# A change to a kernel

A Trainium2 kernel in raw Bass. Each change is traced through the code before it is run; then its result is given, and at the end why.

## The inputs

From the reference program:

~~~python
kernel_name = 'mk_hybrid_d2_jaxref_r8_948e2f'
~~~

The reference program's inputs, by name, type and shape:

~~~text
L0_attn_a_x: float32 [2, 1024, 128]
L0_attn_a_query_proj: float32 [16, 64, 128]
L0_attn_a_key_proj: float32 [128, 64]
L0_attn_a_value_proj: float32 [128, 64]
L0_attn_a_output_proj: float32 [128, 16, 64]
L0_attn_b_w_q: float32 [16, 64, 128]
L0_attn_b_w_k: float32 [16, 64, 128]
L0_attn_b_w_v: float32 [16, 64, 128]
L0_attn_b_w_o: float32 [128, 1024]
L0_ffn_weight: float32 [128, 128]
L0_ffn_bias: float32 [128]
L1_attn_a_Wq: float32 [128, 16, 64]
L1_attn_a_Wkv_down: float32 [128, 32]
L1_attn_a_Wk_up: float32 [32, 16, 64]
L1_attn_a_Wv_up: float32 [32, 16, 64]
L1_attn_a_Wout: float32 [16, 64, 128]
L1_attn_b_Q_w: float32 [16, 128, 64]
L1_attn_b_Q_b: float32 [16, 64]
L1_attn_b_K_w: float32 [16, 128, 64]
L1_attn_b_K_b: float32 [16, 64]
L1_attn_b_V_w: float32 [16, 128, 64]
L1_attn_b_V_b: float32 [16, 64]
L1_attn_b_O_w: float32 [16, 64, 128]
L1_attn_b_O_b: float32 [128]
L1_ffn_router: float32 [128, 8]
L1_ffn_experts_gate: float32 [8, 128, 64]
L1_ffn_experts_up: float32 [8, 128, 64]
L1_ffn_experts_down: float32 [8, 64, 128]
L1_ffn_shared_gate: float32 [128, 128]
L1_ffn_shared_up: float32 [128, 128]
L1_ffn_shared_down: float32 [128, 128]
~~~

## The kernel

This version passes the check below. Parts that the changes do not touch are left out, as marked.

~~~python
import numpy as np
import concourse.bass as bass
from concourse import mybir
from contextlib import ExitStack, contextmanager
F32 = mybir.dt.float32
F32R = mybir.dt.float32r
I32 = mybir.dt.int32
BF16 = mybir.dt.bfloat16
ALU = mybir.AluOpType
ACT = mybir.ActivationFunctionType
AX = mybir.AxisListType
B, S, D = 2, 1024, 128
# ... lines 13 to 37 left out
def phase(nc):
    semaphores = []
    with ExitStack() as ctx:
        def sem(name):
            semaphores.append(nc.alloc_semaphore(name=name))
# ... lines 43 to 217 left out
        for one in step:
            link(one(), behind=len(parts) - 1)
    link.settle()
    for one in last:
        one().then_inc(ready, 1)
def norm_phase(nc, m, a, dram, first):
    tag, linear = "n2", True
    with phase(nc) as (ctx, new_sem):
# ... lines 226 to 238 left out
        at, latent_weights = 0, []
        for width in (D, LATENT, LATENT, D):
            latent_weights.append(flat_p[:, at:at + H * width].rearrange("p (h c) -> p h c", c=width))
# ... lines 242 to 259 left out
        def _(pe):
            def turn(g):
# ... lines 262 to 275 left out
            if linear:
                for pair in groups[::2]:
                    for g in (pair, pair + 1):
                        pe.wait_ge(quantised, g - first + 1)
                        turn(g)
# ... lines 281 to 290 left out
            for g in groups:
                pe.wait_ge(normed[g % 2], normed_by(int(linear), g))
                turn(g)
# ... lines 294 to 369 left out
def attention_phase(nc, m, a, tag, dram, after, causal, biased=False, shared=False):
    with phase(nc) as (ctx, new_sem):
# ... lines 372 to 391 left out
        ITEMS = PAIRS * B
        QT = S // P
        steps = [(s, k) for s in range(2) for k in range((s + 1) * TPG if causal else QT)]
        NS = len(steps)
        unit_steps = [[j for j, (s, _) in enumerate(steps) if s == half] for half in range(2)]
        chunks = []
        for t in range(QT):
            keys = (t + 1) * P if causal else S
            for part, lo in enumerate(range(0, keys, BANK)):
                chunks.append((t, part, lo, min(lo + BANK, keys)))
        split_max = [any(part for t, part, _, _ in chunks if t // TPG == s) for s in range(2)]
        last_chunk = [max(c for c, (t, _, _, _) in enumerate(chunks) if t // TPG == s) for s in range(2)]
        TOTAL = ITEMS * NS
# ... lines 405 to 422 left out
        uses = [(i * NS + at, kind, i, part) for i in range(ITEMS) for (kind, part), at in when.items()]
        if shared:
            uses += [(at, kind, b, part) for kind, b, part, at in
                     (("k", 0, 0, -20), ("k", 0, 1, -19), ("v", 0, 0, -18), ("k", 1, 0, -17), ("k", 1, 1, -16),
                      ("v", 1, 0, -14))]
        uses.sort()
        use_of = {(kind, i, part): n for n, (_, kind, i, part) in enumerate(uses)}
        uses_at = {}
        for n, (g, kind, i, part) in enumerate(uses):
            uses_at.setdefault(g, []).append((n, kind, i, part))
        EARLY_USES = sum(g < 0 for g, *_ in uses)
        def small_of(n):
            return mix if n < EARLY_USES and n % 2 else small
        FIRST = uses[0][0]
        LAST = uses[-1][0] + 1
        BEGIN = FIRST - FIRST % 2
        rounds = [(kind, i, part) for _, kind, i, part in uses if kind in "qk"]
# ... lines 440 to 444 left out
        def sums_until(g):
            return sum(1 for x in range(min(g, TOTAL - 1) + 1) if step(x)[2] > 0)
        sums_done = []
        for g in range(TOTAL):
            sums_done.append((sums_done[-1] if sums_done else 0) + (step(g)[2] > 0))
        ring_slot = [n - 1 for n in sums_done]
        step_of_ring = [g for g in range(TOTAL) if step(g)[2] > 0]
# ... lines 452 to 461 left out
        def _(pe):
            def scores(g):
                i, s, k, lo = step(g)
                if g >= 2:
                    pe.wait_ge(exped, g - 1)
                else:
                    pe.wait_ge(maxed, EARLY)
                if g == first_step(i, s):
                    pe.wait_ge(small_out, use_of["top", i, s] + 1)
                out, width = score[g % 2], BANK - lo
                diagonal = causal and k >= s * TPG
                for head, rows in enumerate(HEADS):
                    nc.tensor.matmul(out[:, head, 0:width], a.k[rows, key_slot(i, 3), k * P:(k + 1) * P],
                                     a.q[rows, i % 3, s * BANK + lo:(s + 1) * BANK], start=True, stop=False)
                for head, rows in enumerate(HEADS):
                    last = nc.tensor.matmul(out[:, head, 0:width], a.pick[rows, :], a.max_row[rows, s, lo:BANK],
                                            start=False, stop=not diagonal)
                if diagonal:
                    for half in range(2):
                        for head, rows in enumerate(HEADS):
                            last = nc.tensor.matmul(out[:, head, half * HD:(half + 1) * HD], a.causal[rows, half, :],
                                                    a.shifted_ident[rows, 0, 0:HD], start=False, stop=half == 1)
                last.then_inc(scored, 1)
            def chunk(c):
# ... lines 486 to 488 left out
                elif c >= 3:
                    pe.wait_ge(maxed, c - 2)
                if part == 0 and t % TPG == 0:
# ... lines 492 to 494 left out
                    elif i < B:
# ... lines 496 to 522 left out
            def use_small(n, kind, i, part):
                small = small_of(n)
                if n >= EARLY_USES:
                    pe.wait_ge(small_out, n)
                elif n >= 2:
                    pe.wait_ge(small_out, n - 1)
                if kind in "qk":
                    weights = w.q[:, i // B, :] if kind == "q" else w.k[:, 0 if shared else i // B, :]
                    at = i % B * S + part * BANK
                    last = nc.tensor.matmul(small, weights, m.xn_t[:, at:at + BANK], start=True, stop=True)
                elif kind == "v":
                    width = HD if shared else P
                    for t in range(BANK // width):
                        at = i % B * S + part * BANK + t * P
                        last = nc.tensor.matmul(small[:, t * width:(t + 1) * width], m.xn_t[:, at:at + P],
                                                w.v[:, 0 if shared else i // B, :], start=True, stop=True)
                elif kind == "top":
                    pe.wait_ge(max_ready, unit(i, part) + 1)
                    last = nc.tensor.transpose(small[:, 0:P], a.neg_max[:, part, 0, :], m.ident[:])
                elif kind == "total":
                    pe.wait_ge(summed, sums_done[end_step(i, part) - 1])
                    for head, rows in enumerate(HEADS):
                        last = nc.tensor.matmul(small[rows, :], a.ones[:], a.sums[:, unit(i, part) % 2, head, :],
                                                start=True, stop=True)
                else:
                    pe.wait_ge(normed, unit(i, part) + 1)
                    with_bias = biased and i // B == 0
                    if with_bias:
                        nc.tensor.matmul(small, m.ones_row[:], a.y_bias[:], start=True, stop=False)
                    for t in range(TPG):
                        last = nc.tensor.matmul(small[:, t * P:(t + 1) * P], a.mixed[:, t * P:(t + 1) * P],
                                                w.o[:, i // B, :], start=not with_bias,
                                                stop=not with_bias or t == TPG - 1)
                last.then_inc(small_mm, 1)
# ... lines 557 to 562 left out
            for g in range(BEGIN, LAST, 2):
                if 0 <= g + LEAD < TOTAL:
                    chunk(g + LEAD)
                for one in (g, g + 1):
                    if 0 <= one < TOTAL:
                        scores(one)
                if 0 <= g + 1 + LEAD < TOTAL:
                    chunk(g + 1 + LEAD)
                for use in uses_at.get(g, ()):
                    use_small(*use)
                for one in (g, g + 1):
                    if 0 <= one - LAG < TOTAL:
                        mix_step(one - LAG)
                for use in uses_at.get(g + 1, ()):
                    use_small(*use)
        @block.scalar
        def _(act):
            def exps(g):
                i, s, k, lo = step(g)
                act.wait_ge(scored, g + 1)
                if k > 0 and ring_slot[g] >= RING:
                    before = step_of_ring[ring_slot[g] - RING]
                    act.wait_ge(weighed, before + 1)
                    act.wait_ge(summed, sums_done[before])
                elif k == 0 and i > 0:
                    act.wait_ge(small_mm, use_of["total", i - 1, s] + 1)
                act.activation(probabilities(g)[:, :, lo:BANK], score[g % 2][:, :, 0:BANK - lo], ACT.Exp)\
                    .then_inc(exped, 1)
# ... lines 591 to 596 left out
            def take_small(n, kind, i, part):
# ... lines 598 to 613 left out
                elif kind == "v":
# ... lines 615 to 621 left out
                elif kind == "top":
# ... lines 623 to 632 left out
            for g in range(BEGIN, LAST, 2):
                for one in (g, g + 1):
                    if 0 <= one < TOTAL:
                        exps(one)
                for n, kind, i, part in uses_at.get(g, ()):
                    if kind != "out":
                        take_small(n, kind, i, part)
                for one in (g, g + 1):
                    if 0 <= one - LAG < TOTAL:
# ... lines 642 to 644 left out
                for n, kind, i, part in uses_at.get(g + 1, ()):
                    if kind != "out":
                        take_small(n, kind, i, part)
        @block.vector
        def _(dve):
# ... lines 650 to 721 left out
            for g in range(BEGIN, LAST + 1):
                if 0 <= g + LEAD < TOTAL:
# ... lines 724 to 731 left out
                for n, kind, i, part in uses_at.get(g - 1, ()):
# ... lines 733 to 735 left out
        def _(pool):
# ... lines 737 to 755 left out
            for g in range(BEGIN, LAST + 1):
                if 0 <= g - 1 < TOTAL and step(g - 1)[2] > 0:
                    add_up(g - 1)
                for n, kind, i, part in uses_at.get(g, ()):
# ... lines 760 to 777 left out
def stream_phase(nc, m, a, dram):
    with phase(nc) as (ctx, new_sem):
# ... lines 780 to 802 left out
            return [(s, k) for s in range(2) for k in range((s + 1) * TPG if causal else QT)]
        def chunks_of(causal):
            return [(t, part, lo, min(lo + BANK, (t + 1) * P if causal else S)) for t in range(QT)
                    for part, lo in enumerate(range(0, (t + 1) * P if causal else S, BANK))]
        items, owners, all_steps, all_chunks, begins = [], [], [], [], []
        for n, layer in enumerate(layers):
            for b in range(B):
                for pair in range(PAIRS):
                    if pair == 0 or not layer["shared"]:
                        owners.append([])
                    owners[-1].append(len(items))
                    begins.append(len(all_steps))
                    all_steps += [(len(items), s, k) for s, k in steps_of(layer["causal"])]
                    all_chunks += [(len(items), *one) for one in chunks_of(layer["causal"])]
                    items.append((n, b, pair, len(owners) - 1))
        ITEMS, TOTAL = len(items), len(all_steps)
        begins.append(TOTAL)
        def layer_of(i):
            return layers[items[i][0]]
        def weights(i):
            return weights_of(a, layer_of(i)["tag"])
        def step(g):
            i, s, k = all_steps[g]
            return i, s, k, max(0, k - s * TPG) * P if layer_of(i)["causal"] else 0
        def tiles(i, s):
            return (s + 1) * TPG if layer_of(i)["causal"] else QT
        def first_step(i, s):
            return begins[i] + (tiles(i, 0) if s else 0)
        def end_step(i, s):
            return first_step(i, s) + tiles(i, s)
        def unit(i, s):
            return 2 * i + s
        def owner(i):
            return items[i][3]
        def starts_owner(i):
            return owners[owner(i)][0] == i
        def owner_done(o):
            return begins[owners[o][-1] + 1]
        def when(i):
            if layer_of(i)["causal"]:
                at = {("top", 0): -6, ("top", 1): 2, ("total", 0): 7, ("out", 0): 13, ("total", 1): 15, ("out", 1): 22,
                      ("q", 0): -15, ("q", 1): -12}
            else:
                at = {("top", 0): -2, ("top", 1): 6, ("total", 0): 11, ("out", 0): 18, ("total", 1): 19, ("out", 1): 26,
                      ("q", 0): -15, ("q", 1): -12}
            if not layer_of(i)["shared"]:
                at |= {("k", 0): -16, ("k", 1): -13, ("v", 0): -8, ("v", 1): -7}
# ... lines 850 to 869 stand in the diff
        uses += [(at, kind, 0, part) for (kind, part), at in
                 (when(0) | {("q", 0): -18, ("q", 1): -8, ("v", 0): -6}).items()]
        norms = []
        for i, (n, b, pair, _) in enumerate(items):
            if (n + 1 < len(layers) or b + 1 < B) and pair == PAIRS - 1:
# ... lines 875 to 885 stand in the diff
            for (kind, part), at in norm_act(n).items():
                act_at.setdefault(start + at, []).append((kind, n, part))
        first_late = min(n for n, (_, kind, i, _) in enumerate(uses) if kind in "qkv" and items[i][0] == 1)
        EARLY_USES = sum(g < 0 for g, *_ in uses)
        def small_of(n):
            return mix if n < EARLY_USES and n % 2 else small
        FIRST, LAST = uses[0][0], uses[-1][0] + 1
        BEGIN = FIRST - FIRST % 2
        BY_VECTOR = ("out", "line")
        rounds = [(kind, i, part) for _, kind, i, part in uses if kind in "qk"]
        round_of = {one: n for n, one in enumerate(rounds)}
        def value_columns(i, head):
            return slice(0, HD) if layer_of(i)["shared"] else HEADS[head]
        sums_done = []
        for g in range(TOTAL):
            sums_done.append((sums_done[-1] if sums_done else 0) + (step(g)[2] > 0))
        ring_slot = [n - 1 for n in sums_done]
        step_of_ring = [g for g in range(TOTAL) if step(g)[2] > 0]
        def probabilities(g):
            i, s, k, _ = step(g)
            return a.sums[:, unit(i, s) % 2] if k == 0 else a.p[:, ring_slot[g] % RING]
        BT = S // P
        evens = m.scratch[:, 0:S]
        even_tiles = evens.rearrange("p (t d) -> p t d", d=D)
        quant = [m.scratch[:, (1 + n) * S:(2 + n) * S] for n in range(4)]
        at = 5 * S
        scales, inverse_scales = m.scratch[:, at:at + BT * NQ], m.scratch[:, at + BT * NQ:at + 2 * BT * NQ]
        at += 2 * BT * NQ
        stats = m.scratch[:, at:at + 6 * BT].rearrange("p (t c) -> p t c", c=6)
        mv = m.scratch[:, at + 6 * BT:at + 8 * BT].rearrange("p (t c) -> p t c", c=2)
        var, rstd, shift = (m.scratch[:, at + n * BT:at + (n + 1) * BT] for n in (8, 9, 10))
        block = ctx.enter_context(nc.Block())
        @block.sync
        def _(sp):
            for dst, name in ((m.router, "router"), (m.gate, "gate"), (m.up, "up"), (m.down, "down")):
                sp.dma_start(dst[:], dram[name]).then_inc(next_in, 16)
            load_weights(sp, a, dram, layers[1]["tag"], next_in)
            sp.wait_ge(next_in, 8 * 16)
        @block.tensor
        def _(pe):
            def scores(g):
                i, s, k, lo = step(g)
                if g >= 2:
                    pe.wait_ge(exped, g - 1)
                else:
                    pe.wait_ge(maxed, EARLY)
                if g == first_step(i, s):
                    pe.wait_ge(small_out, use_of["top", i, s] + 1)
                out, width = score[g % 2], BANK - lo
                diagonal = layer_of(i)["causal"] and k >= s * TPG
                for head, rows in enumerate(HEADS):
                    nc.tensor.matmul(out[:, head, 0:width], a.k[rows, owner(i) % 3, k * P:(k + 1) * P],
                                     a.q[rows, i % 3, s * BANK + lo:(s + 1) * BANK], start=True, stop=False)
                for head, rows in enumerate(HEADS):
                    last = nc.tensor.matmul(out[:, head, 0:width], a.pick[rows, :], a.max_row[rows, s, lo:BANK],
                                            start=False, stop=not diagonal)
                if diagonal:
                    for half in range(2):
                        for head, rows in enumerate(HEADS):
                            last = nc.tensor.matmul(out[:, head, half * HD:(half + 1) * HD], a.causal[rows, half, :],
                                                    a.shifted_ident[rows, 0, 0:HD], start=False, stop=half == 1)
                last.then_inc(scored, 1)
            def chunk(c):
# ... lines 949 to 951 left out
                elif c >= 3:
                    pe.wait_ge(maxed, c - 2)
                if part == 0 and t % TPG == 0:
# ... lines 955 to 957 left out
                    elif starts_owner(i):
# ... lines 959 to 992 left out
                shared = layer_of(i)["shared"]
                width = HD if shared else P
                for t in range(BANK // width):
                    at = b * S + part * BANK + t * P
                    last = nc.tensor.matmul(small[:, t * width:(t + 1) * width], m.xn_t[:, at:at + P],
                                            weights(i).v[:, 0 if shared else pair, :], start=True, stop=True)
                return last
            def use_small(n, kind, i, part):
                small = small_of(n)
                if n >= EARLY_USES:
                    pe.wait_ge(small_out, n)
                elif n >= 2:
                    pe.wait_ge(small_out, n - 1)
                if kind in "qkv" and n == first_late:
                    pe.wait_ge(next_in, 8 * 16)
                if kind in "qk":
                    last = project(small, kind, i, part)
                elif kind == "v":
                    last = values(small, i, part)
                elif kind == "top":
                    pe.wait_ge(max_ready, unit(i, part) + 1)
                    last = nc.tensor.transpose(small[:, 0:P], a.neg_max[:, part, 0, :], m.ident[:])
                elif kind == "total":
                    pe.wait_ge(summed, sums_done[end_step(i, part) - 1])
                    for head, rows in enumerate(HEADS):
                        last = nc.tensor.matmul(small[rows, :], a.ones[:], a.sums[:, unit(i, part) % 2, head, :],
                                                start=True, stop=True)
                elif kind == "out":
                    pe.wait_ge(normed, unit(i, part) + 1)
                    for t in range(TPG):
                        last = nc.tensor.matmul(small[:, t * P:(t + 1) * P], a.mixed[:, t * P:(t + 1) * P],
                                                weights(i).o[:, items[i][2], :], start=True, stop=True)
                elif kind == "turn":
                    if part < 2:
                        pe.wait_ge(quantised, 2 * i + part + 1)
                    else:
                        pe.wait_ge(even_ready, 4 * i + part + 1)
                    for t in range(TPG):
                        last = nc.tensor.transpose(small[:, t * P:(t + 1) * P], even_tiles[:, part % 2 * TPG + t, :],
                                                   m.ident[:])
                else:
                    at = norms[i][1] * S + part * BANK
                    nc.tensor.matmul(small, m.ones_row[:], m.ffn_bias[:], start=True, stop=False)
                    for t in range(TPG):
                        last = nc.tensor.matmul(small[:, t * P:(t + 1) * P], m.xn_t[:, at + t * P:at + (t + 1) * P],
                                                m.ffn_wt[:], start=False, stop=t == TPG - 1)
                last.then_inc(small_mm, 1)
# ... lines 1040 to 1048 stand in the diff
                    use_small(*use)
                for one in (g, g + 1):
                    if 0 <= one - LAG < TOTAL:
                        mix_step(one - LAG)
                for use in uses_at.get(g + 1, ()):
                    use_small(*use)
        @block.scalar
        def _(act):
            def exps(g):
                i, s, k, lo = step(g)
                act.wait_ge(scored, g + 1)
                if k > 0 and ring_slot[g] >= RING:
                    before = step_of_ring[ring_slot[g] - RING]
                    act.wait_ge(weighed, before + 1)
                    act.wait_ge(summed, sums_done[before])
                elif k == 0 and i > 0:
                    act.wait_ge(small_mm, use_of["total", i - 1, s] + 1)
                act.activation(probabilities(g)[:, :, lo:BANK], score[g % 2][:, :, 0:BANK - lo], ACT.Exp)\
                    .then_inc(exped, 1)
            def take_mixed(i, s):
                u = unit(i, s)
                act.wait_ge(weighed, end_step(i, s))
                if u >= 2:
                    act.wait_ge(normed, u - 1)
                act.activation(a.mixed_raw[:, u % 2, :], mix, ACT.Copy).then_inc(mixed_out, 1)
            def take_small(n, kind, i, part):
                small = small_of(n)
                act.wait_ge(small_mm, n + 1)
                if kind == "q":
                    if i >= 3:
                        act.wait_ge(scored, begins[i - 2])
                    last = act.activation(a.q[:, i % 3, part * BANK:(part + 1) * BANK], small, ACT.Copy, scale=SCALE)
                elif kind == "k":
                    if owner(i) >= 3:
                        act.wait_ge(scored, owner_done(owner(i) - 3))
                    last = act.activation(a.k[:, owner(i) % 3, part * BANK:(part + 1) * BANK], small, ACT.Copy)
                elif kind == "v":
                    if owner(i) >= 2:
                        act.wait_ge(weighed, owner_done(owner(i) - 2))
                    if layer_of(i)["shared"]:
                        last = act.activation(a.v[:, owner(i) % 2, :, 0:HD], small.rearrange("p (t c) -> p t c", c=HD),
                                              ACT.Copy)
                    else:
                        last = act.activation(a.v[:, owner(i) % 2, part * TPG:(part + 1) * TPG, :],
                                              small.rearrange("p (t c) -> p t c", c=P), ACT.Copy)
                elif kind == "top":
                    if i >= 1:
                        act.wait_ge(scored, end_step(i - 1, part))
                    for t in range(TPG):
                        last = act.activation(a.max_row[:, part, t * P:(t + 1) * P], small[:, 0:P], ACT.Copy,
                                              scale=a.row_mask[:, t:t + 1])
                elif kind == "total":
                    if unit(i, part) >= 1:
                        act.wait_ge(total_turned, unit(i, part))
                    last = act.activation(a.total[:], small, ACT.Copy)
                else:
                    at = norms[i][1] * S + part % 2 * BANK
                    last = act.activation(m.xn_t[:, at:at + BANK], small, ACT.Copy)
                last.then_inc(small_out, 1)
            def root(n, part):
                act.wait_ge(var_ready, 2 * n + part + 1)
                act.activation(var, var, ACT.Sqrt).then_inc(std_ready, 1)
            def make_even(n, part):
                base = norms[n][1] * BT
                act.wait_ge(shift_ready, 2 * n + part // 2 + 1)
                if part >= 2:
                    act.wait_ge(small_mm, use_of["turn", n, part - 2] + 1)
                for t in range(part % 2 * TPG, part % 2 * TPG + TPG):
                    last = act.activation(even_tiles[:, t, :], m.x[:, base + t, :], ACT.Identity, bias=shift[:, t:t + 1],
# ... lines 1118 to 1126 stand in the diff
                for one in (g, g + 1):
                    if 0 <= one - LAG < TOTAL:
                        i, s, _, _ = step(one - LAG)
                        if one - LAG + 1 == end_step(i, s):
                            take_mixed(i, s)
                for n, kind, i, part in uses_at.get(g + 1, ()):
                    if kind not in BY_VECTOR:
                        take_small(n, kind, i, part)
                for one in (g, g + 1):
                    for kind, n, part in act_at.get(one, ()):
                        if kind == "root":
                            root(n, part)
                        else:
                            make_even(n, part)
        @block.vector
        def _(dve):
            v = nc.vector
            link = chain(dve, norm_step)
            def row_max(c):
                i, t, part, lo, hi = all_chunks[c]
                s = t // TPG
                split = any(one[0] == i and one[2] and one[1] // TPG == s for one in all_chunks[begins[i]:begins[i + 1]])
                dve.wait_ge(chunked, c + 1)
                if split:
                    out = a.half_max[:, part, t % TPG, :]
                    if part == 0 and t % TPG == 0 and unit(i, s) > 0:
                        dve.wait_ge(max_ready, unit(i, s))
                else:
                    out = a.neg_max[:, s, 0, t % TPG:P:HD]
                    if t % TPG == 0 and i >= 1:
                        dve.wait_ge(small_mm, use_of["top", i - 1, s] + 1)
                last = v.tensor_reduce(out, chunk_ps(c)[:, :, 0:hi - lo], AX.X, ALU.max, negate=True)
                last.then_inc(maxed, 1)
                ends = c + 1 == begins[i + 1] or all_chunks[c + 1][1] // TPG != s
                if ends and split:
                    if i >= 1:
                        dve.wait_ge(small_mm, use_of["top", i - 1, s] + 1)
                    dve.wait_ge(maxed, c + 1)
                    v.tensor_reduce(a.neg_max[:, s, 0, :].rearrange("p (h t) -> p t h", h=2)[:, 0:TPG, :],
                                    a.half_max[:].rearrange("p a t h -> p t h a"), AX.X, ALU.min)\
                        .then_inc(max_ready, 1)
                elif ends:
                    dve.wait_ge(maxed, c + 1)
                    v.sem_inc(max_ready, 1)
            def turn_total(i, s):
                dve.wait_ge(small_out, use_of["total", i, s] + 1)
                if unit(i, s) >= 1:
# ... lines 1174 to 1199 left out
            def add_line(n, i, part):
                dve.wait_ge(small_mm, n + 1)
                add_to_x(norms[i][1], part)
# ... lines 1203 to 1206 left out
            def norm_work(kind, n, part):
                base = norms[n][1] * BT
                if kind == "stats":
                    first = use_of["line", n, part % 2] if part >= 2 else use_of["out", norms[n][2], part % 2]
# ... lines 1211 to 1214 left out
                elif kind == "gather":
# ... lines 1216 to 1219 left out
                elif kind == "invert":
# ... lines 1221 to 1223 left out
                elif part < 24:
# ... lines 1225 to 1228 left out
                    if part == 24:
                        link.settle()
                    quantise_step(part // 2, part % 2).then_inc(quantised, 1)
            def quantise_step(part, half):
                columns = slice(half * BANK, (half + 1) * BANK)
                y, power, z, up = (one[:, columns] for one in quant)
                even = evens[:, columns]
                big, blocks = 1.5 * 2.0 ** 20, TPG * NQ
                scale, inverse_scale = (one[:, half * blocks:(half + 1) * blocks] for one in (scales, inverse_scales))
                def split(one):
                    return one.rearrange("p (b q) -> p b q", q=QB)
                def wide(one):
                    return one.unsqueeze(2).to_broadcast([P, blocks, QB])
                if part == 0:
                    return v.tensor_reduce(scale, split(even), AX.X, ALU.max, apply_absolute_value=True)
                if part == 1:
                    return v.tensor_scalar(scale, scale, 1.0 / FP6_MAX, 1e-30, ALU.mult, ALU.max)
                if part == 2:
                    return v.reciprocal(inverse_scale, scale)
                if part == 3:
                    return v.tensor_tensor(split(y), split(even), wide(inverse_scale), ALU.mult)
                if part == 4:
                    return v.tensor_scalar(power.bitcast(I32), y.bitcast(I32), 0x7F800000, None, ALU.bitwise_and)
                if part == 5:
                    return v.tensor_scalar(power, power, 1.0, None, ALU.max)
                if part == 6:
                    return v.scalar_tensor_tensor(z, power, big, y, ALU.mult, ALU.add)
                if part == 7:
                    return v.scalar_tensor_tensor(z, power, -big, z, ALU.mult, ALU.add)
                if part == 8:
                    return v.tensor_tensor(y, z, y, ALU.subtract)
                if part == 9:
                    return v.scalar_tensor_tensor(up, power, 1 / 16, y, ALU.mult, ALU.is_le)
                if part == 10:
                    return v.tensor_tensor(up, up, power, ALU.mult)
                if part == 11:
                    return v.scalar_tensor_tensor(z, up, -1 / 8, z, ALU.mult, ALU.add)
                return v.tensor_tensor(split(even), split(z), wide(scale), ALU.mult)
            turns_at, inverts_at, norms_at = {}, {}, {}
            for i in range(ITEMS):
                for s in range(2):
                    at = begins[i] + when(i)["total", s] + 1
                    turns_at[at] = (i, s)
                    inverts_at[at + 1] = (i, s)
                    norms_at[at + 4] = (i, s)
            def take_small(g):
# ... lines 1275 to 1282 stand in the diff
                if 0 <= g + LEAD < TOTAL:
# ... lines 1284 to 1289 stand in the diff
                    turn_total(*turns_at[g])
                if g in inverts_at:
                    invert(*inverts_at[g])
                    spread_inverse(*inverts_at[g])
                for work in dve_at.get(g, ()):
                    norm_work(*work)
        @block.gpsimd
        def _(pool):
            def round_off(n, kind, i, part):
                pool.wait_ge(small_out, n + 1)
                cols = slice(part * BANK, (part + 1) * BANK)
                if kind == "k":
                    if owner(i) >= 2:
                        pool.wait_ge(chunked, owner_done(owner(i) - 2))
                    src, dst = a.k[:, owner(i) % 3, cols], a.k_near[:, owner(i) % 2, cols]
                else:
                    if i >= 2:
                        pool.wait_ge(chunked, begins[i - 1])
                    src, dst = a.q[:, i % 3, cols], a.q_near[:, i % 2, cols]
                pool.tensor_copy(dst, src).then_inc(rounded, 1)
            def add_up(g):
                i, s, k, lo = step(g)
                pool.wait_ge(exped, g + 1)
                if k == 1:
                    pool.wait_ge(weighed, g)
                else:
                    pool.wait_ge(summed, sums_done[g] - 1)
                sums = a.sums[:, unit(i, s) % 2, :, lo:BANK]
                pool.tensor_tensor(sums, sums, probabilities(g)[:, :, lo:BANK], ALU.add).then_inc(summed, 1)
            for g in range(BEGIN, LAST + 1):
                if 0 <= g - 1 < TOTAL and step(g - 1)[2] > 0:
                    add_up(g - 1)
                for n, kind, i, part in uses_at.get(g, ()):
                    if kind in "qk":
                        round_off(n, kind, i, part)
def latent_phase(nc, m, a, tag, dram, after):
    with phase(nc) as (ctx, new_sem):
        def sem(name):
            return new_sem(f"{name}_{tag}")
        next_in, cleared = sem("next_in"), sem("cleared")
        small_mm, small_out, rounded = sem("small_mm"), sem("small_out"), sem("rounded")
        chunked, maxed, max_ready = sem("chunked"), sem("maxed"), sem("max_ready")
        scored, exped, weighed, mixed_out = sem("scored"), sem("exped"), sem("weighed"), sem("mixed_out")
        inverted, normed = sem("inverted"), sem("normed")
        w = weights_of(a, tag)
        score, mix, small = m.ps[:, 0:4, :], m.ps[:, 6, :], m.ps[:, 7, :]
        chunk_banks = m.ps[:, 4:6, :], m.ps[:, 0:2, :], m.ps[:, 2:4, :]
# ... lines 1337 to 1339 left out
        ITEMS = H // 4 * B
# ... lines 1341 to 1344 left out
        NS = len(steps)
        first = [steps.index((s, 0)) for s in range(UNITS)]
        chunks = []
        for s in range(UNITS):
# ... lines 1349 to 1351 left out
            elif s == 1:
                groups = [[(t, 0, 3 * P, 0, 0)], [(u, 0, 4 * P, 0, 0)]]
            elif s == 2:
# ... lines 1355 to 1360 left out
        NC = len(chunks)
# ... lines 1362 to 1364 left out
        TOTAL, CHUNKS_IN_ALL = ITEMS * NS, ITEMS * NC
# ... lines 1366 to 1383 left out
        uses = [(i * NS + at, kind, i, part) for i in range(ITEMS) for (kind, part), at in when.items()]
        uses += [(at, kind, b, part) for kind, b, part, at in
                 (("k", 0, 0, -11), ("k", 0, 1, -6), ("v", 0, 0, -4), ("k", 1, 0, -2), ("k", 1, 1, 2), ("v", 1, 0, 8))]
        uses.sort()
        use_of = {(kind, i, part): n for n, (_, kind, i, part) in enumerate(uses)}
        uses_at = {}
        for n, (g, kind, i, part) in enumerate(uses):
            uses_at.setdefault(g, []).append((n, kind, i, part))
        EARLY_USES = sum(g < 0 for g, *_ in uses)
        def small_of(n):
            return mix if n < EARLY_USES and n % 2 else small
        FIRST, END = uses[0][0], uses[-1][0] + 1
        rounds = [(kind, i, part) for _, kind, i, part in uses if kind in "qk"]
# ... lines 1397 to 1409 left out
        def _(pe):
            def scores(g):
                i, s, n = step(g)
                if g >= 1:
                    pe.wait_ge(exped, g)
                else:
                    pe.wait_ge(maxed, EARLY)
                if n == 0:
                    pe.wait_ge(small_out, use_of["top", i, s] + 1)
                for k, at, lo in tiles_of(s, n):
                    for head, rows in enumerate(QUADRANTS):
                        nc.tensor.matmul(score[:, head, at:at + QW - lo], a.k[rows, i % B, k * P:(k + 1) * P],
                                         a.q[rows, i % 3, s * QW + lo:(s + 1) * QW], start=at == 0, stop=False,
                                         skip_group_check=True)
                for k, at, lo in tiles_of(s, n):
                    for head, rows in enumerate(QUADRANTS):
                        last = nc.tensor.matmul(score[:, head, at:at + QW - lo], a.pick4[rows, :],
                                                a.max_row[rows, s % 2, lo:QW], start=False, stop=True,
                                                skip_group_check=True)
                if n == s:
                    for _, at, _ in tiles_of(s, n):
                        for quarter in range(4):
                            for head, rows in enumerate(QUADRANTS):
                                lo = at + quarter * LATENT
                                last = nc.tensor.matmul(score[:, head, lo:lo + LATENT], a.tri_scores[rows, quarter, :],
                                                        a.unit32[rows, :], start=False, stop=True,
                                                        skip_group_check=True)
                last.then_inc(scored, 1)
            def chunk(c):
# ... lines 1439 to 1441 left out
                elif c >= 3:
# ... lines 1443 to 1480 left out
            def use_small(n, kind, i, part):
                small = small_of(n)
                if n >= EARLY_USES:
                    pe.wait_ge(small_out, n)
                elif n >= 2:
                    pe.wait_ge(small_out, n - 1)
                if kind in "qk":
                    weights = w.q[:, i // B, :] if kind == "q" else w.k[:, 0, :]
                    at = i % B * S + part * BANK
                    last = nc.tensor.matmul(small, weights, m.xn_t[:, at:at + BANK], start=True, stop=True)
                elif kind == "v":
                    for t in range(S // P):
                        at = i * S + t * P
                        last = nc.tensor.matmul(small[:, t * LATENT:(t + 1) * LATENT], m.xn_t[:, at:at + P],
                                                w.v[:, 0, 0:LATENT], start=True, stop=True)
                elif kind == "top":
                    pe.wait_ge(max_ready, unit(i, part) + 1)
                    for t in range(2):
                        last = nc.tensor.transpose(small[:, t * P:(t + 1) * P], a.neg_max[:, part % 2, t, :], m.ident[:])
                else:
                    pe.wait_ge(normed, unit(i, part) + 1)
                    for t in range(2):
                        last = nc.tensor.matmul(small[:, t * P:(t + 1) * P], a.mixed[:, t * P:(t + 1) * P],
                                                w.o[:, i // B, :], start=True, stop=True)
                last.then_inc(small_mm, 1)
            for g in range(FIRST, END):
# ... lines 1507 to 1509 left out
                if 0 <= g < TOTAL:
                    scores(g)
                for use in uses_at.get(g, ()):
                    use_small(*use)
                for c in behind:
                    chunk(c)
                if 0 <= g - 1 < TOTAL:
                    mix_step(g - 1)
        @block.scalar
        def _(act):
            def exps(g):
                i, s, n = step(g)
                act.wait_ge(scored, g + 1)
                if g >= SLOTS:
                    act.wait_ge(weighed, g - SLOTS + 1)
                act.activation(probs[:, g % SLOTS, :, 0:width(s, n)], score[:, :, 0:width(s, n)], ACT.Exp)\
                    .then_inc(exped, 1)
# ... lines 1527 to 1532 left out
            def take_small(n, kind, i, part):
                small = small_of(n)
                act.wait_ge(small_mm, n + 1)
                if kind in "qk":
                    if kind == "q" and i >= 3:
                        act.wait_ge(scored, (i - 2) * NS)
                    dst = a.k[:, i, part * BANK:(part + 1) * BANK] if kind == "k" else \
                        a.q[:, i % 3, part * BANK:(part + 1) * BANK]
                    last = act.activation(dst, small, ACT.Copy, scale=SCALE if kind == "q" else 1.0)
                elif kind == "v":
                    last = act.activation(a.v[:, i, :, 0:LATENT],
                                          small[:, 0:QW].rearrange("p (t c) -> p t c", c=LATENT), ACT.Copy)
                else:
                    if unit(i, part) >= 2:
                        before = unit(i, part) - 2
                        act.wait_ge(scored, end_step(before // UNITS, before % UNITS))
                    last = act.activation(a.max_row[:, part % 2, 0:QW], small[:, 0:QW], ACT.Copy)
                last.then_inc(small_out, 1)
            for g in range(FIRST, END):
                if 0 <= g < TOTAL:
                    exps(g)
                for n, kind, i, part in uses_at.get(g, ()):
                    if kind != "out":
                        take_small(n, kind, i, part)
                if 0 <= g - 1 < TOTAL:
# ... lines 1558 to 1561 left out
        def _(dve):
# ... lines 1563 to 1600 left out
            for g in range(FIRST, END):
# ... lines 1602 to 1606 left out
                for n, kind, i, part in uses_at.get(g, ()):
# ... lines 1608 to 1614 left out
        def _(pool):
# ... lines 1616 to 1633 left out
            for g in range(FIRST, END):
                for n, kind, i, part in uses_at.get(g, ()):
# ... lines 1636 to 1639 left out
def experts_phase(nc, m, a, tag, then_norm=False, out=None):
    with phase(nc) as (ctx, new_sem):
# ... lines 1642 to 1686 left out
        def _(pe):
            def turn(n, g):
# ... lines 1689 to 1748 left out
            turn(0, 0)
            for g in range(1, GROUPS):
                turn(0, g)
# ... lines 1752 to 1766 left out
            if then_norm:
                for g in range(EARLY):
                    turn(1, g)
                keep_busy(4, 4)
                turn(1, EARLY)
# ... lines 1772 to 1953 left out
        for i, one in enumerate(a.weights):
# ... lines 1955 to 1980 left out
        def attention(tag, after=None, **how):
# ... lines 1982 to 2029 left out
~~~

## The check

Each version is built for the chip and then run in the instruction-level simulator with its race detector on. The run must end, and the outputs must be finite and agree with the reference within bounds. A version can fail by a data race, a semaphore race, a deadlock, NaN or inf, wrong values, a read of memory that it has not written, or a refusal by the build. The simulator fills memory that was never written with NaN and refuses most reads of bytes that still belong to an earlier tile. The race detector takes semaphore waits and drains, with what follows from them, as order. Queue order serves between TensorE's matmuls and transposes, except in the row-tile case below; on another engine it does not order a compute instruction's write after an earlier compute instruction's read, whatever the distance. It also counts as data races, when nothing orders them, two engines on one PSUM bank and 32-partition quadrant, reads included; two matmuls from different row tiles of one tiling mode into one bank and quadrant; and two Pool instructions in which different Q7 cores both read or both write the same 16 partitions, the cores being counted from each operand's start partition. A wait on an engine's compute instruction covers its earlier compute instructions. Most reads of SBUF or PSUM bytes last written under another tensor's name are refused, padding included.

## Change 1, to the kernel above

~~~diff
--- before.py
+++ after.py
@@ -850,20 +850,23 @@
             elif starts_owner(i):
                 at |= {("k", 0): -20, ("k", 1): -19, ("v", 0): -18}
             return at
+        BETWEEN = ("turn", "line")
         HALVES = (4, 3, 4)
         def quantise_at(n, piece):
             return 9 + piece * HALVES[n] // 2
+        def all_quantised(n):
+            return quantise_at(n, 25) + quantise_at(n, 25) % 2
         def norm_uses(n):
-            at = quantise_at(n, 25)
+            at = all_quantised(n)
             return {("turn", 0): at + 2, ("turn", 1): at + 4, ("line", 0): at + 6, ("line", 1): at + 8,
                     ("turn", 2): at + 17, ("turn", 3): at + 19}
         def norm_dve(n):
-            at = quantise_at(n, 25)
+            at = all_quantised(n)
             return {("stats", 0): 2, ("stats", 1): 3, ("gather", 0): 5, ("invert", 0): 6, ("stats", 2): at + 8,
                     ("stats", 3): at + 10, ("gather", 1): at + 11, ("invert", 1): at + 13} | \
                 {("quantise", piece): quantise_at(n, piece) for piece in range(26)}
         def norm_act(n):
-            at = quantise_at(n, 25)
+            at = all_quantised(n)
             return {("root", 0): 5, ("even", 0): 7, ("even", 1): 8, ("root", 1): at + 12, ("even", 2): at + 14,
                     ("even", 3): at + 15}
         uses = [(begins[i] + at, kind, i, part) for i in range(1, ITEMS) for (kind, part), at in when(i).items()]
@@ -875,11 +878,11 @@
                 norms.append((begins[i] + when(i)["out", 1], b, i))
         uses += [(start + at, kind, n, part) for n, (start, _, _) in enumerate(norms)
                  for (kind, part), at in norm_uses(n).items()]
-        uses.sort()
+        uses.sort(key=lambda use: (use[0] - (use[1] in BETWEEN) / 2, *use[1:]))
         use_of = {(kind, i, part): n for n, (_, kind, i, part) in enumerate(uses)}
-        uses_at, dve_at, act_at = {}, {}, {}
+        uses_at, between_at, dve_at, act_at = {}, {}, {}, {}
         for n, (g, kind, i, part) in enumerate(uses):
-            uses_at.setdefault(g, []).append((n, kind, i, part))
+            (between_at if kind in BETWEEN else uses_at).setdefault(g, []).append((n, kind, i, part))
         for n, (start, _, _) in enumerate(norms):
             for (kind, part), at in norm_dve(n).items():
                 dve_at.setdefault(start + at, []).append((kind, n, part))
@@ -1040,9 +1043,12 @@
             for g in range(BEGIN, LAST, 2):
                 if 0 <= g + LEAD < TOTAL:
                     chunk(g + LEAD)
-                for one in (g, g + 1):
-                    if 0 <= one < TOTAL:
-                        scores(one)
+                if 0 <= g < TOTAL:
+                    scores(g)
+                for use in between_at.get(g, ()):
+                    use_small(*use)
+                if 0 <= g + 1 < TOTAL:
+                    scores(g + 1)
                 if 0 <= g + 1 + LEAD < TOTAL:
                     chunk(g + 1 + LEAD)
                 for use in uses_at.get(g, ()):
@@ -1118,9 +1124,13 @@
                                           scale=rstd[:, t:t + 1])
                 last.then_inc(even_ready, 1)
             for g in range(BEGIN, LAST, 2):
-                for one in (g, g + 1):
-                    if 0 <= one < TOTAL:
-                        exps(one)
+                if 0 <= g < TOTAL:
+                    exps(g)
+                for n, kind, i, part in between_at.get(g, ()):
+                    if kind not in BY_VECTOR:
+                        take_small(n, kind, i, part)
+                if 0 <= g + 1 < TOTAL:
+                    exps(g + 1)
                 for n, kind, i, part in uses_at.get(g, ()):
                     if kind not in BY_VECTOR:
                         take_small(n, kind, i, part)
@@ -1275,8 +1285,6 @@
                 for n, kind, i, part in uses_at.get(g, ()):
                     if kind == "out":
                         add_out(n, i, part)
-                    elif kind in BY_VECTOR:
-                        add_line(n, i, part)
             for g in range(BEGIN, LAST + 1):
                 if g % 2 == 0:
                     take_small(g - 1)
@@ -1284,6 +1292,9 @@
                     row_max(g + LEAD)
                 if g % 2 == 1:
                     take_small(g - 1)
+                for n, kind, i, part in between_at.get(g, ()):
+                    if kind in BY_VECTOR:
+                        add_line(n, i, part)
                 if g in norms_at:
                     normalise(*norms_at[g])
                 if g in turns_at:
~~~

### Trace

1. The hunks in diff order.
 - `BETWEEN = ("turn", "line")` is new. `all_quantised(n)` rounds `quantise_at(n, 25)` up to even, and it becomes the base of `norm_uses`, `norm_dve` and `norm_act`.
 - The sort key subtracts one half from the position of a `turn` or `line` use. These uses go into a new table `between_at` and leave `uses_at`.
 - TensorE loop: `scores(g)`, then `between_at.get(g)`, then `scores(g + 1)`. This touches banks `small`, `score[0]`, `score[1]` and semaphores `small_mm`, `small_out`.
 - ScalarE loop: the same interleave with `exps` and `take_small`.
 - VectorE: `take_small(g)` no longer calls `add_line`.
 - VectorE loop: `between_at.get(g)` is served for `line` after `row_max` and the odd-g `take_small`.

2. The new base positions. `HALVES = (4, 3, 4)` gives `quantise_at(0, 25) = 9 + 25*4//2 = 59`, `quantise_at(1, 25) = 9 + 75//2 = 46`, and `quantise_at(2, 25) = 59`. Rounding up gives 60, 46 and 60. The base is always even.

3. Offsets of the between uses with base 60: turn 0 at 62, turn 1 at 64, line 0 at 66, line 1 at 68, turn 2 at 77, turn 3 at 79. With base 46 they are 48, 50, 52, 54, 63, 65. The first four are even and the last two are odd in every norm.

4. Parity of `start`. `norms.append((begins[i] + when(i)["out", 1], b, i))` adds 22 (causal) or 26 (not causal) to `begins[i]`. One item adds `(s + 1) * TPG` steps for s = 0 and 1 when causal. `BANK` is TPG tiles of P and S is two banks, so TPG = 4 and the item has 4 + 8 = 12 steps. A non-causal item has 2 * 8 = 16. Every `begins[i]` is therefore a sum of even numbers, and `start` is even. The absolute positions keep the parities of step 3.

5. The sort order against the issue order for even positions. A use at even g gets key g − 0.5, behind ordinary uses at g − 1 and ahead of those at g. TensorE issues uses of g − 1 at the end of the trip for g − 2, then the between uses of g, then the ordinary ones of g. ScalarE has the same order. The number n and the queue order agree for turn 0, turn 1, line 0 and line 1.

6. Does VectorE serve `line` in order? At even g it runs `take_small(g - 1)`, which covers `out` uses of g − 1, then `row_max(g + LEAD)`, then `add_line` for g. An `out` at g itself comes in trip g + 1 after `row_max`. `chunk(g + LEAD)` stands in front of the between uses on TensorE, so `row_max(g + LEAD)` depends on nothing behind the `line`. This question closes on `chunk(g + LEAD)` being first in the trip.

7. The quantised wait for turn 0 and 1. `pe.wait_ge(quantised, 2 * i + part + 1)` needs pieces 24 and 25. For n = 0 piece 24 stands at 57 and piece 25 at 59, while turn 0 stands at 62. VectorE reaches them with row maxima only up to 59 + LEAD, whose chunks TensorE issued in earlier trips. No cycle appears here.

8. Bank `small` under the new interleave. `use_small` begins with `pe.wait_ge(small_out, n)` once n >= EARLY_USES, and each reader begins with a wait on `small_mm` of n + 1. Writer and reader of `small` alternate strictly. Scores go to `score[g % 2]` behind `pe.wait_ge(exped, g - 1)`, so placing a use between two scores opens no bank conflict.

9. Who issues turn 2 and turn 3? The TensorE loop is `for g in range(BEGIN, LAST, 2)` with `BEGIN = FIRST - FIRST % 2`, so g takes only even values. In the trip it calls `between_at.get(g, ())` once. The other lookup, `uses_at.get(g + 1, ())`, covers odd positions, but `turn` entries are no longer in `uses_at`. No line reads `between_at` at g + 1. For n = 0, turn 2 lies at start + 77 and turn 3 at start + 79, both odd. TensorE never issues either.

10. Does another engine cover the gap? ScalarE's loop also steps by two and reads `between_at.get(g, ())` only, so its `take_small` for turn 2 is skipped as well. VectorE walks every g but acts only for kinds in `BY_VECTOR = ("out", "line")`. Neither `small_mm` nor `small_out` is raised for these two uses.

11. The numbers still count them: `use_of` and n come from `enumerate(uses)`, which holds all six norm uses. Let turn 2 of norm 0 be number N. Uses 0 to N − 1 raise `small_out` to N. The next issued use has a number of at least N + 1 and starts with `pe.wait_ge(small_out, n)`, hence a wait for N + 1 or more. ScalarE or VectorE could raise the semaphore only after `small_mm` reaches that use's number + 1, and TensorE raises `small_mm` only after this wait. The count stays at N.

12. Is there a later use to get stuck? Norm 0 belongs to the first batch of the first layer, and `HALVES` has three entries, so whole batches of items follow, each with `q`, `top`, `total` and `out` uses. Even without turn 3, TensorE arrives at one of them and blocks, and ScalarE and VectorE then wait for `scored`, `chunked` or `small_mm`.

13. Could data damage show earlier? Before start + 77 all uses are issued in number order with their waits. VectorE's stats 2 and 3 moved along with the lines, to base + 8 and base + 10 after lines at base + 6 and base + 8. `even` 2 waits on the `turn` 0 number, which is issued. The body of `stats` is partly left out, but its visible first line names the `line` use it follows.

14. Weighing. The interleave is orderly for even positions. The two late turns at base + 17 and base + 19 fall on odd positions that no stepped-by-two loop looks up. This holds on every schedule and stops TensorE at its next use of `small`. The forecast is a hang in the stream phase.

Verdict before the run: it deadlocks (chance of passing: 3 in 100).

### Result

The version deadlocked.

~~~text
DeadlockException: Deadlock detected!
simulate(): machine quiescent with 8 timeline(s) still parked — deadlock:
  Core 0: ACT waits for PE, PE waits for ACT.
  Core 0: ACT is stuck at I-9105 (EventSemaphore, just before kernel.py:1109): small_mm_stream (Sem101) is 119 and must be >= 123. PE I-3316 (Matmult, kernel.py:1026) would add 1, but comes 4 instructions after I-3312, where PE is stuck; 218 more instructions would add to it.
  Core 0: PE is stuck at I-3312 (EventSemaphore, just before kernel.py:1026): small_out_stream (Sem102) is 119 and must be >= 121. ACT I-9106 (Activation, kernel.py:1109) would add 1, but comes 1 instruction after I-9105, where ACT is stuck; 218 more instructions would add to it.
  Core 0: SP is stuck at I-14649 (EventSemaphore, just after kernel.py:367): barrier_Pool_Activation_PE_DVE_SP_release (Sem97) is 0 and must be >= 1. PL I-14652 (EventSemaphore, just before kernel.py:45) would add 4, but comes 524 instructions after I-13856, where PL is stuck; 11 more instructions would add to it.
  Core 0: PL is stuck at I-13856 (TensorTensor, kernel.py:1329): weighed_stream (Sem110) is 216 and must be >= 217. PE I-3320 (Matmult, kernel.py:985) would add 1, but comes 7 instructions after I-3312, where PE is stuck; 231 more instructions would add to it.
  Core 0: DVE is stuck at I-11839 (TensorTensor, kernel.py:1216): small_mm_stream (Sem101) is 119 and must be >= 122. PE I-3316 (Matmult, kernel.py:1026) would
~~~

## Trying a fix

Steps 9 to 11 found it: `small_out_stream` stays at 119 while PE needs 121, so uses 119 and 120 (likely turns 2 and 3 of norm 0) were never issued. Both turns need even offsets; moving them keeps number order, which a second odd lookup would have to restore.

~~~diff
--- before.py
+++ after.py
@@ -860,5 +860,5 @@
             at = all_quantised(n)
             return {("turn", 0): at + 2, ("turn", 1): at + 4, ("line", 0): at + 6, ("line", 1): at + 8,
-                    ("turn", 2): at + 17, ("turn", 3): at + 19}
+                    ("turn", 2): at + 18, ("turn", 3): at + 20}
         def norm_dve(n):
             at = all_quantised(n)
~~~

With an even base and even start, all six between uses fall on positions that the TensorE and ScalarE loops look up, in number order. `even` 2 and 3 stand at base + 14 and + 15, before the turns. The risk is a projection placed before the later turn 3, or a hidden fault in the left-out statistics code. The moves are only one or two positions, so passing is likely. Chance of passing: 88 in 100.

The patched version passed the check.

The run confirms that even offsets let every numbered use be issued, and that nothing behind the hang fails the check; the patched version was not run on a chip. The patch cures the fault and adds no wait. It keeps the whole interleave and gives up only one position for each late turn. Lookups of `between_at` at `g + 1` in the TensorE and ScalarE loops are another place to mend; no run tested them.

## Why change 1 failed

The code gives the rule: a numbered use has to be issued, because `pe.wait_ge(small_out, n)` counts every lower number. Before the change `uses_at.get(g + 1, ())` in both stepping loops served the odd positions. A chip would hang as well: the hang page of the Trainium skill names an unsatisfiable set of semaphore waits as a usual cause (not run).

The trace in hindsight. The forecast was right, and by the true cause. Step 9 decided it, step 10 extended it to ScalarE, and step 11 gave the arithmetic; with N = 119 and two skipped uses, the next issued one waits for 121, which fits its "N + 1 or more". The bases 60, 46 and 60 and the odd positions 77 and 79 recount correctly. The printed part of the first run's message names no race. Step 13 rested partly on the left-out `stats` body, and the passing run found no fault there.

To carry over. When uses move into a new table that loops stepping by two look up only at `g`, compute the parity of every position in that table, and check that each numbered use is really issued, because the semaphore waits count the skipped ones too.
